# A change to a kernel

A Trainium2 kernel in Tile for eight cores. Each change is traced through the code before it is run; then its result is given, and at the end why.

## The inputs

From the reference program:

~~~python
kernel_name = 'mk_conv_attn_hybrid_d2_conv_nchw512_r2_44bffa'
~~~

The reference program's inputs, by name, type and shape, before any split over the cores:

~~~text
x: bfloat16 [4, 256, 32, 32]
L0_conv_wq: bfloat16 [32, 256]
L0_conv_wk: bfloat16 [32, 256]
L0_conv_wv: bfloat16 [256, 256]
L0_conv_gamma: bfloat16 [1]
L1_attn_gn_scale: bfloat16 [256]
L1_attn_gn_bias: bfloat16 [256]
L1_attn_w_qkv: bfloat16 [256, 768]
L1_attn_b_qkv: bfloat16 [768]
L1_attn_w_proj: bfloat16 [256, 256]
L1_attn_b_proj: bfloat16 [256]
L1_ffn_Wr: bfloat16 [256, 8]
L1_ffn_br: bfloat16 [8]
L1_ffn_W1: bfloat16 [8, 256, 1024]
L1_ffn_b1: bfloat16 [8, 1024]
L1_ffn_W2: bfloat16 [8, 1024, 256]
L1_ffn_b2: bfloat16 [8, 256]
~~~

## The kernel

This version passes the check below. Parts that the changes do not touch are left out, as marked.

~~~python
import numpy as np
from contextlib import ExitStack
from concourse import mybir, bass
from concourse.libnrt import PhysicalAddress, get_dma_mask_from_physical, logical_to_physical_core_id
from concourse.kernels.custom_comms.operand import DstId, remote_transfer
F32 = mybir.dt.float32
BF = mybir.dt.bfloat16
I32 = mybir.dt.int32
I16 = mybir.dt.int16
A = mybir.ActivationFunctionType
ALU = mybir.AluOpType
AX = mybir.AxisListType
PSUM = bass.MemoryType.PSUM
ET = mybir.EngineType
NG = 2
TG = 256
CAP = 64
NS = 8 * CAP
SAFE = 80.0
def input_shard_spec():
    return {"x": (("core_a", "core_b"), None, None, None)}
def bc(ap, axis, n):
    u = ap.unsqueeze(axis)
    shp = list(u.shape)
    shp[axis] = n
    return u.to_broadcast(shp)
def phys_of(arm, logical):
    return logical_to_physical_core_id(logical, arm.node_id_4, trn_type="TRN2")
def send(arm, dst_phys, remote_sem, src, dst, one=False):
    pa = PhysicalAddress.from_phys(dst_phys)
    mask = get_dma_mask_from_physical(arm.pa.phys, dst_phys)
    return remote_transfer(
        dst_ids=[DstId(rid=pa.rid, pnc=pa.pnc)],
        dma_engine_mask=mask & -mask if one else mask,
        remote_sem=remote_sem.sem, src=src, dst=dst)
def n_engines(src_phys, dst_phys):
    return bin(get_dma_mask_from_physical(src_phys, dst_phys)).count("1")
def kernel(tc, ins, outs):
    nc = tc.nc
    ins = {k: v[tuple(slice(None) for _ in v.shape)] for k, v in ins.items()}
    pid = nc.sync.partition_id()
    half = pid % 2
    GROUP = [list(range(8))]
    with ExitStack() as es:
        cp = es.enter_context(tc.tile_pool(name="const", bufs=1))
        wk = es.enter_context(tc.tile_pool(name="work", bufs=2))
        pp = es.enter_context(tc.tile_pool(name="pbuf", bufs=4))
        l0cm = tc.tile_pool(name="l0", bufs=1)
        lp = l0cm.__enter__()
        psS = es.enter_context(tc.tile_pool(name="psS", bufs=2, space=PSUM))
        psA = es.enter_context(tc.tile_pool(name="psA", bufs=2, space=PSUM))
        psG = es.enter_context(tc.tile_pool(name="psG", bufs=2, space=PSUM))
        es.enter_context(tc.manual_schedule(engines={ET.PE, ET.Activation, ET.DVE, ET.SP}))
        def S():
            return psS.tile([128, 2, 512], F32, name="S", tag="S")
        def ACC():
            return psA.tile([128, 512], F32, name="acc", tag="acc")
        def GEN(shape, dt=F32):
            return psG.tile(shape, dt, name="gen", tag="gen")
        mm = nc.tensor.matmul
        nc.scalar.preload_act_table_set("natural_log_exp_and_others")
        wqk_sb = cp.tile([64, 256], BF, name="wqk_sb")
        nc.scalar.dma_start(out=wqk_sb[0:32], in_=ins["L0_conv_wq"])
        nc.scalar.dma_start(out=wqk_sb[32:64], in_=ins["L0_conv_wk"])
        x_sb = lp.tile([128, 2, 1024], BF, name="x_sb")
# ... lines 66 to 68 left out
        wv_sb = cp.tile([128, 2, 256], BF, name="wv_sb")
        nc.scalar.dma_start(out=wv_sb[:], in_=ins["L0_conv_wv"].rearrange("(t p) c -> p t c", p=128))
        gam = cp.tile([128, 1], BF, name="gam")
        nc.scalar.dma_start(out=gam[:], in_=ins["L0_conv_gamma"].unsqueeze(0).to_broadcast([128, 1]))
        wqkv_sb = lp.tile([128, 2, 768], BF, name="wqkv_sb")
        nc.sync.dma_start(out=wqkv_sb[:], in_=ins["L1_attn_w_qkv"].rearrange("(t p) c -> p t c", p=128))
        gns = cp.tile([128, 2], BF, name="gns")
        gnb = cp.tile([128, 2], BF, name="gnb")
        nc.sync.dma_start(out=gns[:], in_=ins["L1_attn_gn_scale"].rearrange("(t p) -> p t", p=128))
        nc.sync.dma_start(out=gnb[:], in_=ins["L1_attn_gn_bias"].rearrange("(t p) -> p t", p=128))
        bq_sb = cp.tile([1, 768], BF, name="bq_sb")
        nc.sync.dma_start(out=bq_sb[:], in_=ins["L1_attn_b_qkv"].unsqueeze(0))
        wp_sb = cp.tile([128, 2, 256], BF, name="wp_sb")
        nc.sync.dma_start(out=wp_sb[:], in_=ins["L1_attn_w_proj"].rearrange("(t p) c -> p t c", p=128))
        bp_sb = cp.tile([1, 256], BF, name="bp_sb")
        nc.sync.dma_start(out=bp_sb[:], in_=ins["L1_attn_b_proj"].unsqueeze(0))
        br_sb = cp.tile([1, 8], BF, name="br_sb")
        nc.sync.dma_start(out=br_sb[:], in_=ins["L1_ffn_br"].unsqueeze(0))
        wr_sb = cp.tile([128, 2, 8], BF, name="wr_sb")
        nc.sync.dma_start(out=wr_sb[:], in_=ins["L1_ffn_Wr"].rearrange("(t p) c -> p t c", p=128))
        b1_sb = cp.tile([8, 1024], BF, name="b1_sb")
        nc.sync.dma_start(out=b1_sb[:], in_=ins["L1_ffn_b1"])
        b2_sb = cp.tile([8, 256], BF, name="b2_sb")
        nc.sync.dma_start(out=b2_sb[:], in_=ins["L1_ffn_b2"])
        W1 = [cp.tile([128, 2, 1024], BF, name=f"w1_{e}") for e in range(8)]
        W2 = [cp.tile([128, 8, 256], BF, name=f"w2_{e}") for e in range(8)]
        def load_w1(e):
            nc.sync.dma_start(out=W1[e][:], in_=ins["L1_ffn_W1"][e].rearrange("(t p) h -> p t h", p=128))
        def load_w2(e):
            nc.sync.dma_start(out=W2[e][:], in_=ins["L1_ffn_W2"][e].rearrange("(t p) c -> p t c", p=128))
        for e in range(7):
            load_w1(e)
        jmp = cp.tile([128, 128], F32, name="jmp")
        nc.gpsimd.iota(jmp[:], pattern=[[1, 128]], base=0, channel_multiplier=-1, allow_small_or_imprecise_dtypes=True)
        warm = cp.tile([128, 512], BF, name="warm")
        nc.vector.memset(warm[:], 0.0)
        onesb = cp.tile([128, 128], BF, name="onesb")
        nc.vector.memset(onesb[:], 1.0)
        quart = cp.tile([128, 1], BF, name="quart")
        nc.vector.memset(quart[:], 0.25)
        eps5 = cp.tile([128, 1], F32, name="eps5")
        nc.vector.memset(eps5[:], 1e-5)
        identb = cp.tile([128, 128], BF, name="identb")
        nc.vector.tensor_scalar(identb[:], jmp[:], 0.0, None, op0=ALU.is_equal)
        identf = cp.tile([128, 128], F32, name="identf")
        nc.vector.tensor_scalar(identf[:], jmp[:], 0.0, None, op0=ALU.is_equal)
        onesf = cp.tile([128, 128], F32, name="onesf")
        nc.vector.memset(onesf[:], 1.0)
        v0 = lp.tile([128, 8, 257], BF, name="v0")
        nc.gpsimd.memset(v0[:, :, 256:257], 1.0)
        mhalf = cp.tile([128, 2], F32, name="mhalf")
        nc.gpsimd.memset(mhalf[:], -0.5)
        jg = cp.tile([128, 16, 8], I32, name="jg")
        nc.gpsimd.iota(jg[:], pattern=[[8, 16], [0, 8]], base=0, channel_multiplier=-1)
        jgf = cp.tile([128, 128], F32, name="jgf")
        nc.gpsimd.tensor_copy(jgf[:], jg[:].rearrange("p a b -> p (a b)"))
        U = cp.tile([128, 128], BF, name="U")
        nc.gpsimd.tensor_scalar(U[:], jmp[:], 0.0, None, op0=ALU.is_gt)
        wr3 = lp.tile([128, 2, 3, 256], BF, name="wr3")
        for k in range(2):
            nc.gpsimd.tensor_copy(wr3[:, k].rearrange("p t (h d) -> p t h d", h=8), wqkv_sb[:, k].rearrange("p (h t d) -> p t h d", h=8, t=3))
        bq3 = cp.tile([1, 3, 256], BF, name="bq3")
        nc.gpsimd.tensor_copy(bq3[:].rearrange("p t (h d) -> p t h d", h=8), bq_sb[:].rearrange("p (h t d) -> p t h d", h=8, t=3))
        iot = cp.tile([128, NS], I16, name="iot")
        nc.gpsimd.iota(iot[:], pattern=[[1, NS]], base=1, channel_multiplier=0)
        eid = cp.tile([128, 8], F32, name="eid")
        nc.gpsimd.iota(eid[:], pattern=[[1, 8]], base=0, channel_multiplier=0, allow_small_or_imprecise_dtypes=True)
        eoff4 = cp.tile([1, 2, 2, 8], BF, name="eoff4")
        nc.gpsimd.memset(eoff4[:], 0.0)
        nc.gpsimd.iota(eoff4[:, 1], pattern=[[0, 2], [CAP, 8]], base=0, channel_multiplier=0, allow_small_or_imprecise_dtypes=True)
        one4 = cp.tile([1, 2, 2, 8], BF, name="one4")
        nc.gpsimd.memset(one4[:], 0.0)
        nc.gpsimd.memset(one4[:, 1], 1.0)
        Ee = cp.tile([8, 8, CAP], F32, name="Ee")
        nc.gpsimd.iota(Ee[:], pattern=[[1, 8], [0, CAP]], base=0, channel_multiplier=-1, allow_small_or_imprecise_dtypes=True)
        E = cp.tile([8, NS], BF, name="E")
        nc.gpsimd.tensor_scalar(E[:], Ee[:].rearrange("p a b -> p (a b)"), 0.0, None, op0=ALU.is_equal)
        v1 = cp.tile([128, 8, 8, 33], BF, name="v1")
        nc.gpsimd.memset(v1[:, :, :, 32:33], 1.0)
        hp_ = cp.tile([128, 4], F32, name="hp_")
        nc.gpsimd.iota(hp_[:], pattern=[[32, 4]], base=0, channel_multiplier=-1, allow_small_or_imprecise_dtypes=True)
        hlo = cp.tile([128, 4], F32, name="hlo")
        nc.gpsimd.tensor_scalar(hlo[:], hp_[:], 0.0, None, op0=ALU.is_le)
        hhi = cp.tile([128, 4], F32, name="hhi")
        nc.gpsimd.tensor_scalar(hhi[:], hp_[:], -32.0, None, op0=ALU.is_gt)
        hmask = cp.tile([128, 4], F32, name="hmask")
        nc.gpsimd.tensor_tensor(hmask[:], hlo[:], hhi[:], op=ALU.mult)
        pw = S()
        def dummy(n, i=0, w=512):
            for _ in range(n):
                mm(pw[:, i, 0:w], warm[:, 0:128], warm[:, 0:w], start=True, stop=True, skip_group_check=True)
# ... lines 160 to 163 left out
        wqT = cp.tile([128, 2, 4, 32], BF, name="wqT")
        wkT = cp.tile([128, 2, 4, 32], BF, name="wkT")
# ... lines 166 to 172 left out
        wvT = cp.tile([128, 2, 256], BF, name="wvT")
        nc.scalar.copy(wvT[:], pt2[:])
        dummy(1)
        qT0 = lp.tile([128, 1024], BF, name="qT0")
        kT0 = lp.tile([128, 512], BF, name="kT0")
        sa = S()
        for k in range(2):
            mm(sa[:, 0], wkT[:, k].rearrange("p a b -> p (a b)"), x_sb[:, k, 0:512], start=(k == 0), stop=(k == 1))
        for k in range(2):
            mm(sa[:, 1], wqT[:, k].rearrange("p a b -> p (a b)"), x_sb[:, k, 0:512], start=(k == 0), stop=(k == 1))
        gamf = cp.tile([128, 1], F32, name="gamf")
        nc.vector.tensor_copy(gamf[:], gam[:])
        nc.vector.tensor_copy(kT0[:], sa[:, 0])
        nc.scalar.copy(qT0[:, 0:512], sa[:, 1])
        gq0 = ACC()
        for k in range(2):
            mm(gq0[:], wqT[:, k].rearrange("p a b -> p (a b)"), x_sb[:, k, 512:1024], start=(k == 0), stop=(k == 1))
        nc.scalar.copy(qT0[:, 512:1024], gq0[:])
        def l0_scores(ip):
            s = S()
            for r in range(2):
                ib = 2 * ip + r
                rg = 32 * (ib % 4)
                mm(s[:, r], qT0[rg:rg + 32, ib * 128:(ib + 1) * 128], kT0[rg:rg + 32, :], start=True, stop=True)
            return s
        def l0_v(ip, eng):
            g = GEN([128, 2, 256])
            for r in range(2):
                ib = 2 * ip + r
                for k in range(2):
                    mm(g[:, r], x_sb[:, k, ib * 128:(ib + 1) * 128], wvT[:, k], start=(k == 0), stop=(k == 1))
            if eng is nc.scalar:
                nc.scalar.activation(v0[:, 2 * ip:2 * ip + 2, 0:256], g[:], A.Copy, scale=gamf[:])
            else:
                nc.vector.tensor_scalar(v0[:, 2 * ip:2 * ip + 2, 0:256], g[:], gamf[:], None, op0=ALU.mult)
        sqq = lp.tile([128, 1024], BF, name="sqq")
        sqk = lp.tile([128, 512], BF, name="sqk")
        nc.vector.tensor_tensor(sqk[:], kT0[:], kT0[:], op=ALU.mult)
        for ch in range(2):
# ... lines 212 to 219 left out
        nmx = wk.tile([128, 2], F32, name="nmx")
# ... lines 221 to 225 left out
        nm1 = wk.tile([2, 1], F32, name="nm1")
        nc.vector.tensor_reduce(nm1[:], pn2[0:2, 0:128], axis=AX.X, op=ALU.max)
        Ss.append(l0_scores(1))
        pn3 = ACC()
        mm(pn3[:, 0:1], onesf[0:2, :], nm1[:], start=True, stop=True)
        sh = wk.tile([128, 1], F32, name="sh")
        nc.vector.tensor_scalar(sh[:], pn3[:, 0:1], -0.5, SAFE, op0=ALU.mult, op1=ALU.add)
        shift0 = cp.tile([128, 1], F32, name="shift0")
        nc.vector.tensor_scalar(shift0[:], sh[:], 0.0, None, op0=ALU.min)
        l0_v(2, nc.vector)
        l0_v(3, nc.vector)
        xT = lp.tile([128, 4, 256], BF, name="xT")
# ... lines 238 to 242 left out
        g1 = cp.tile([128, 128], F32, name="g1")
        nc.vector.tensor_scalar(g1[:], jgf[:], 0.0, 1.0 / 8192, op0=ALU.is_le, op1=ALU.mult)
        Gm = cp.tile([128, 128], F32, name="Gm")
        nc.vector.scalar_tensor_tensor(Gm[:], jgf[:], -8.0, g1[:], op0=ALU.is_gt, op1=ALU.mult)
        gnsf = cp.tile([128, 2], F32, name="gnsf")
        nc.vector.tensor_copy(gnsf[:], gns[:])
        os_ = [ACC(), ACC(), GEN([128, 512]), GEN([128, 512])]
        for ip in range(4):
            P = pp.tile([128, 2, 512], BF, name="P", tag="P")
# ... lines 252 to 258 left out
        t0 = lp.tile([128, 4, 256], F32, name="t0")
        t1b = lp.tile([128, 4, 256], BF, name="t1b")
        sqt = lp.tile([128, 4, 256], BF, name="sqt")
        base = cp.tile([128, 4, 256], F32, name="base")
        sm = lp.tile([128, 4], F32, name="sm")
        ss = lp.tile([128, 4], F32, name="ss")
        den = lp.tile([128, 4], F32, name="den")
        deni = lp.tile([128, 4], F32, name="deni")
        junk = lp.tile([128, 256], BF, name="junk")
        pw = S()
        def den_of(jb):
            nc.vector.tensor_scalar(den[:, jb:jb + 1], os_[jb][:, 256:257], 1e-30, None, op0=ALU.max)
# ... lines 271 to 280 left out
        mean = lp.tile([128, 4], F32, name="mean")
        nc.vector.tensor_scalar(mean[:], sm[:], 1.0 / 256, None, op0=ALU.mult)
        msq = lp.tile([128, 4], F32, name="msq")
        nc.vector.tensor_tensor(msq[:], mean[:], mean[:], op=ALU.mult)
        var = lp.tile([128, 4], F32, name="var")
        nc.vector.scalar_tensor_tensor(var[:], ss[:], 1.0 / 256, msq[:], op0=ALU.mult, op1=ALU.subtract)
        dummy(13)
        rl = lp.tile([128, 4], F32, name="rl")
        nc.scalar.activation(rl[:], var[:], A.Ln, bias=eps5[:])
        rs = lp.tile([128, 4], F32, name="rs")
        nc.scalar.activation(rs[:], rl[:], A.Exp, scale=-0.5)
        nm2 = lp.tile([128, 4], F32, name="nm2")
# ... lines 293 to 301 left out
        r1 = lp.tile([128, 4], F32, name="r1")
        nc.vector.tensor_scalar(r1[:], rs[:], 1.0, None, op0=ALU.add)
        hTo = cp.tile([128, 1024], BF, name="hTo")
        hTp = cp.tile([128, 1024], BF, name="hTp")
        sto = cp.tile([128, 4], F32, name="sto")
        stp = cp.tile([128, 4], F32, name="stp")
# ... lines 308 to 330 left out
        gate = cp.tile([128, 4], F32, name="gate")
        nc.sync.dma_start(out=gate[:], in_=stp[:])
        wrf = cp.tile([128, 2, 8], F32, name="wrf")
# ... lines 334 to 339 left out
        cm = cp.tile([128, 8], F32, name="cm")
        nc.vector.tensor_scalar(cm[:], pm[:, 0:8], 1.0 / 256, None, op0=ALU.mult)
        brb = cp.tile([128, 8], F32, name="brb")
        nc.vector.tensor_copy(brb[:], pm[:, 8:16])
        wrc = cp.tile([128, 2, 8], F32, name="wrc")
        nc.vector.tensor_tensor(wrc[:], wrf[:], bc(cm[:], 1, 2), op=ALU.subtract)
        wr2 = cp.tile([128, 2, 2, 8], BF, name="wr2")
# ... lines 347 to 351 left out
        wpT = lp.tile([128, 2, 256], BF, name="wpT")
# ... lines 353 to 359 left out
        gmu = cp.tile([128, 2, 2], F32, name="gmu")
        nc.vector.tensor_copy(gmu[:], ggv)
        gb_ = cp.tile([128, 2], F32, name="gb_")
        nc.vector.scalar_tensor_tensor(gb_[:], gmu[:, :, 0], -1.0, gmu[:, :, 0], op0=ALU.mult, op1=ALU.mult)
        gvar = cp.tile([128, 2], F32, name="gvar")
        nc.vector.tensor_tensor(gvar[:], gb_[:], gmu[:, :, 1], op=ALU.add)
        gl_ = cp.tile([128, 2], F32, name="gl_")
        nc.scalar.activation(gl_[:], gvar[:], A.Ln, bias=eps5[:])
        grs = cp.tile([128, 2], F32, name="grs")
        nc.scalar.activation(grs[:], gl_[:], A.Exp, scale=-0.5)
        wpr = cp.tile([128, 2, 2, 8], BF, name="wpr")
        pwr = GEN([128, 2, 8])
# ... lines 372 to 376 left out
        W3 = cp.tile([128, 2, 3, 256], BF, name="W3")
        for k in range(2):
            nc.vector.tensor_scalar(W3[:, k, 0:2, 0:128], wr3[:, k, 0:2, 0:128], gnsf[:, k:k + 1], grs[:, k:k + 1], op0=ALU.mult, op1=ALU.mult)
        Aa = cp.tile([128, 2], F32, name="Aa")
        nc.gpsimd.tensor_tensor(Aa[:], gnsf[:], grs[:], op=ALU.mult)
        mA = cp.tile([128, 2], F32, name="mA")
        nc.gpsimd.tensor_tensor(mA[:], gmu[:, :, 0], Aa[:], op=ALU.mult)
        Bb = cp.tile([128, 2], BF, name="Bb")
        nc.gpsimd.tensor_tensor(Bb[:], gnb[:], mA[:], op=ALU.subtract)
        for k in range(2):
            nc.vector.tensor_scalar(W3[:, k, 2], wr3[:, k, 2], gnsf[:, k:k + 1], grs[:, k:k + 1], op0=ALU.mult, op1=ALU.mult)
        base2 = cp.tile([128, 2, 4, 256], BF, name="base2")
# ... lines 389 to 393 left out
        qm = [cp.tile([128, 4, 512], BF, name=f"qm{g}") for g in range(2)]
        kT = [cp.tile([128, 1024], BF, name=f"kT{g}") for g in range(2)]
        bqk = cp.tile([128, 6], F32, name="bqk")
        bqm = cp.tile([128, 4], F32, name="bqm")
        vbc = cp.tile([128, 2], BF, name="vbc")
        hTs = (hTo, hTp)
        def hview(ch, k, lo, n):
            return hTs[ch][:, k * 512 + lo:k * 512 + lo + n]
        def biases(g, ts):
            pb = GEN([128, 3])
            for t in ts:
                for k in range(2):
                    mm(pb[:, t:t + 1], wr3[:, k, t, g * 128:(g + 1) * 128], Bb[:, k:k + 1], start=(k == 0), stop=False, skip_group_check=True)
                mm(pb[:, t:t + 1], bq3[0:1, t, g * 128:(g + 1) * 128], onesb[0:1, 0:1], start=False, stop=True, skip_group_check=True)
            nc.vector.tensor_copy(bqk[:, 3 * g + ts[0]:3 * g + ts[-1] + 1], pb[:, ts[0]:ts[-1] + 1])
            if 2 in ts:
                nc.vector.tensor_copy(vbc[:, g:g + 1], pb[:, 2:3])
        def mask_q(g, gq, h, lo, n):
            nc.vector.tensor_scalar(qm[g][:, h, lo:lo + n], gq[:, lo:lo + n], bqk[:, 3 * g:3 * g + 1], hmask[:, h:h + 1], op0=ALU.add, op1=ALU.mult)
        def make_k(g, ch, eng):
            gk = GEN([128, 512])
            for k in range(2):
                mm(gk[:], W3[:, k, 1, g * 128:(g + 1) * 128], hview(ch, k, 0, 512), start=(k == 0), stop=(k == 1))
            dst = kT[g][:, ch * 512:(ch + 1) * 512]
            nc.vector.tensor_scalar(dst, gk[:], bqk[:, 3 * g + 1:3 * g + 2], None, op0=ALU.add)
        def make_v(ip):
            g = GEN([128, 2, 256])
            for r in range(2):
                b = 2 * ip + r
                for k in range(2):
                    mm(g[:, r], hview(b // 4, k, (b % 4) * 128, 128), W3[:, k, 2], start=(k == 0), stop=(k == 1))
            nc.vector.tensor_copy(v1[:, 2 * ip:2 * ip + 2, :, 0:32], g[:].rearrange("p a (h d) -> p a h d", h=8))
        sk = S()
        gq_ = ACC()
        for k in range(2):
            mm(sk[:, 0], W3[:, k, 1, 0:128], hview(0, k, 0, 512), start=(k == 0), stop=(k == 1))
        biases(0, (0, 1))
        for k in range(2):
            mm(gq_[:], W3[:, k, 0, 0:128], hview(0, k, 0, 512), start=(k == 0), stop=(k == 1))
        nc.vector.tensor_scalar(bqm[:], hmask[:], bqk[:, 0:1], None, op0=ALU.mult)
        for k in range(2):
            mm(sk[:, 1], W3[:, k, 1, 0:128], hview(1, k, 0, 512), start=(k == 0), stop=(k == 1))
        mask_q(0, gq_, 0, 0, TG)
        mask_q(0, gq_, 1, 0, TG)
        mask_q(0, gq_, 2, 0, TG)
        nc.scalar.activation(qm[0][:, 3, 0:TG], gq_[:, 0:TG], A.Identity, scale=hmask[:, 3:4], bias=bqm[:, 3:4])
        nc.scalar.activation(kT[0][:], sk[:].rearrange("p a b -> p (a b)"), A.Identity, bias=bqk[:, 1:2])
        for h in range(4):
            mask_q(0, gq_, h, TG, TG)
        for k in range(2):
            nc.vector.tensor_scalar(W3[:, k, 0:2, 128:256], wr3[:, k, 0:2, 128:256], gnsf[:, k:k + 1], grs[:, k:k + 1], op0=ALU.mult, op1=ALU.mult)
        nc.vector.tensor_copy(wpr[:, 0], pwr[:])
        nc.vector.tensor_tensor(wpr[:, 1], pwr[:], wpr[:, 0], op=ALU.subtract)
# ... lines 447 to 450 left out
        SCALE = float(1.0 / np.sqrt(32.0))
        prow = cp.tile([1, 256], BF, name="prow")
        prowc = cp.tile([128, 2], F32, name="prowc")
        baseT = cp.tile([128, 2, 2, 512], BF, name="baseT")
        lb = cp.tile([128, 4, 8], F32, name="lb")
        b1T = cp.tile([128, 8, 8], BF, name="b1T")
        b2bc = cp.tile([128, 4, 256], BF, name="b2bc")
        def prep():
            gq = GEN([128, 512])
            for k in range(2):
                mm(gq[:], W3[:, k, 0, 128:256], hview(0, k, 0, 512), start=(k == 0), stop=(k == 1))
            biases(1, (0, 1, 2))
            mask_q(1, gq, 0, 0, 512)
            mask_q(1, gq, 1, 0, 512)
# ... lines 465 to 467 left out
            mask_q(1, gq, 2, 0, 512)
            mask_q(1, gq, 3, 0, 512)
# ... lines 470 to 485 left out
            pwb = wk.tile([128, 2, 2, 8], BF, name="pwb")
            pwf = wk.tile([128, 2, 8], F32, name="pwf")
# ... lines 488 to 526 left out
        G = [dict(t=t) for t in range(NG)]
        for t in range(NG):
            G[t]["att"] = cp.tile([128, 2, 256], BF, name=f"att{t}")
            G[t]["attT"] = cp.tile([128, 2, 256], BF, name=f"attT{t}")
            G[t]["t2"] = cp.tile([128, 2, 256], F32, name=f"t2_{t}")
            G[t]["t2T"] = cp.tile([128, 2, 256], F32, name=f"t2T_{t}")
            G[t]["DT"] = cp.tile([128, 4, 256], BF, name=f"DT{t}")
            G[t]["ob"] = cp.tile([128, 2, 256], BF, name=f"ob{t}")
        l0cm.__exit__(None, None, None)
        lp2 = es.enter_context(tc.tile_pool(name="late", bufs=1, reuse_waits="tile"))
        for t in range(NG):
            G[t]["hpre"] = lp2.tile([128, 8, 8, CAP], BF, name=f"hpre{t}")
        gTs = lp2.tile([128, 8, 8, CAP], BF, name="gTs")
        every = lp2.tile([128, 7, 2, 2, 256], BF, name="every")
        def norm_group(t, g, ov):
            att = G[t]["att"]
            rc = wk.tile([128, 2, 4], F32, name="arc")
            nc.vector.reciprocal(rc[:], ov[:, :, :, 32])
            for nb in range(2):
                nc.vector.tensor_tensor(att[:, nb, g * 128:(g + 1) * 128].rearrange("p (h d) -> p h d", h=4), ov[:, nb, :, 0:32], bc(rc[:, nb], 2, 32), op=ALU.mult)
        def att_T(t, k):
            ga = GEN([128, 256], BF)
            for nb in range(2):
                nc.tensor.transpose(ga[:, nb * 128:(nb + 1) * 128], G[t]["att"][:, nb, k * 128:(k + 1) * 128], identb[:])
            nc.vector.tensor_copy(G[t]["attT"][:, k], ga[:])
        def front(t):
# ... lines 553 to 566 left out
            mv = wk.tile([128, 2, 2], F32, name="fmv")
            rs = wk.tile([128, 2], F32, name="frs")
            bs = wk.tile([128, 2, 6], F32, name="fbs")
# ... lines 570 to 575 left out
            ve = wk.tile([128, 2], F32, name="ve")
            nc.vector.tensor_scalar(ve[:], mv[:, :, 1], 1e-5, None, op0=ALU.add)
            nc.gpsimd.tensor_tensor(rs[:], ve[:], mhalf[:], op=ALU.pow)
            la = wk.tile([128, 2, 8], F32, name="la")
            nc.vector.tensor_tensor(la[:], gl[:], lb[:, 2 * t:2 * t + 2], op=ALU.add)
# ... lines 581 to 585 left out
            yield
            lg = wk.tile([128, 2, 8], F32, name="lg")
            for nb in range(2):
                nc.vector.scalar_tensor_tensor(lg[:, nb], la[:, nb], rs[:, nb:nb + 1], brb[:], op0=ALU.mult, op1=ALU.add)
            m8 = wk.tile([128, 2, 8], F32, name="m8")
            i8 = wk.tile([128, 2, 8], mybir.dt.uint32, name="i8")
            oh = wk.tile([128, 2, 8], BF, name="oh")
# ... lines 593 to 597 left out
            xt = wk.tile([128, 2, 256], BF, name="xt")
            for nb in range(2):
                nc.vector.tensor_scalar(xt[:, nb], t2[:, nb], mv[:, nb, 0:1], rs[:, nb:nb + 1], op0=ALU.subtract, op1=ALU.mult)
# ... lines 601 to 608 left out
            ohk = wk.tile([128, 2, 8], F32, name="ohk")
            nc.vector.scalar_tensor_tensor(ohk[:], gx[:, 0], float(CAP), oh[:], op0=ALU.is_lt, op1=ALU.mult)
            gx3 = wk.tile([128, 2, 8], F32, name="gx3")
            slot = wk.tile([128, 2], F32, name="slot")
            nc.vector.tensor_tensor(gx3[:], gx[:, 1], ohk[:], op=ALU.mult)
            nc.vector.tensor_reduce(slot[:], gx3[:], axis=AX.X, op=ALU.add)
            D = wk.tile([128, 2, NS], BF, name="D")
            for nb in range(2):
                nc.vector.tensor_scalar(D[:, nb], iot[:], slot[:, nb:nb + 1], None, op0=ALU.is_equal)
            yield
            xg = wk.tile([128, 2, NS], BF, name="xg")
            for k in range(2):
                g = GEN([128, NS])
                for nb in range(2):
                    mm(g[:], xt[:, nb, k * 128:(k + 1) * 128], D[:, nb], start=(nb == 0), stop=(nb == 1))
                if t == 1 and k == 1:
                    nc.scalar.copy(xg[:, k], g[:])
                else:
                    nc.vector.tensor_copy(xg[:, k], g[:])
                yield
            for c in range(2):
                nc.vector.scalar_tensor_tensor(t2T[:, c], gpT[:, c], prowc[:, c:c + 1], baseT[:, 0, c, t * TG:(t + 1) * TG], op0=ALU.add, op1=ALU.add)
            nc.gpsimd.tensor_tensor(t2T[:], t2T[:], baseT[:, 1, :, t * TG:(t + 1) * TG], op=ALU.add)
            d["xg"] = xg
            d["D"] = D
        def make_DT(t, eng):
            d = G[t]
            gd = GEN([128, 4, 256], BF)
            for sb in range(4):
                for nb in range(2):
                    nc.tensor.transpose(gd[:, sb, nb * 128:(nb + 1) * 128], d["D"][:, nb, sb * 128:(sb + 1) * 128], identb[:])
            if eng is nc.scalar:
                nc.scalar.copy(d["DT"][:], gd[:])
            else:
                nc.vector.tensor_copy(d["DT"][:], gd[:])
        def w1_all(t):
            make_DT(t, nc.vector)
            yield 1024
            d = G[t]
            for e in range(8):
                g = GEN([128, 8, CAP])
                for hb in range(8):
                    for k in range(2):
                        mm(g[:, hb], W1[e][:, k, hb * 128:(hb + 1) * 128], d["xg"][:, k, e * CAP:(e + 1) * CAP], start=(k == 0), stop=(k == 1), skip_group_check=True)
                nc.vector.tensor_tensor(d["hpre"][:, e], g[:], bc(b1T[:, :, e], 2, CAP), op=ALU.add)
                yield 1024
        def gelu_pair(t, p):
            nc.scalar.activation(gTs[:, 2 * p:2 * p + 2], G[t]["hpre"][:, 2 * p:2 * p + 2], A.Gelu)
        def w2_pair(t, p, gy, first):
            for hb in range(8):
                for r in range(2):
                    e = 2 * p + r
                    mm(gy[64 * r:64 * r + 64, :], gTs[:, e, hb], W2[e][:, hb], start=(hb == 0 and first), stop=(hb == 7), skip_group_check=True)
        def y_pair(t, p, Y, gz):
            for c in range(2):
                mm(gz[:, c], Y[:, c * 128:(c + 1) * 128], G[t]["DT"][:, p], start=(p == 0 and c == 0), stop=(p == 3), skip_group_check=True)
        def finish_group(t, gz):
            d = G[t]
            for c in range(2):
                nc.vector.tensor_tensor(d["ob"][:, c], gz[:, c], d["t2T"][:, c], op=ALU.add)
        steps = [(t, g, m) for t in range(NG) for g in range(2) for m in range(8)]
        def scores(i):
            t, g, m = steps[i]
            s = S()
            for r in range(2):
                mm(s[:, r].rearrange("p (h n) -> p h n", h=2), kT[g][:, m * 128:(m + 1) * 128], qm[g][:, 2 * r:2 * r + 2, t * TG:(t + 1) * TG], start=True, stop=True, skip_group_check=True)
            return s
        pend = [scores(0), scores(1)]
        fill = []
        ov = None
        def run_fill(n=1):
            cols = 0
            for _ in range(n):
                while fill:
                    try:
                        cols += next(fill[0]) or 0
                        break
                    except StopIteration:
                        fill.pop(0)
            return cols
        def late_norm(t, g, o):
            def gen():
                norm_group(t, g, o)
                yield
                if g == 0:
                    att_T(t, 0)
                    yield
            return gen()
        fill.append(prep())
        for i, (t, g, m) in enumerate(steps):
# ... lines 699 to 703 left out
            P = pp.tile([128, 4, TG], BF, name="P", tag="P")
# ... lines 705 to 710 left out
            if m == 7 and not (t == 1 and g == 1):
                fill.insert(0, late_norm(t, g, ov))
                if t == 0 and g == 1:
                    fill += [front(0), w1_all(0)]
            if i >= 1:
                run_fill(1)
        def back_steps(t, gz):
            gys = []
            for p in range(4):
                gy = ACC()
                w2_pair(t, p, gy[:, 0:256], True)
                Y = wk.tile([128, 256], BF, name="Y")
                nc.vector.tensor_tensor(Y[:], gy[:, 0:256], b2bc[:, p], op=ALU.add)
                gys.append(Y)
                yield
                y_pair(t, p, gys[p], gz)
                yield
        def w1_pair(t, p):
            d = G[t]
            s = S()
            sv = s[:].rearrange("p r (a b) -> p r a b", a=8)
            for r in range(2):
                e = 2 * p + r
                for hb in range(8):
                    for k in range(2):
                        mm(sv[:, r, hb], W1[e][:, k, hb * 128:(hb + 1) * 128], d["xg"][:, k, e * CAP:(e + 1) * CAP], start=(k == 0), stop=(k == 1), skip_group_check=True)
            nc.vector.tensor_tensor(d["hpre"][:, 2 * p:2 * p + 2], sv, bc(b1T[:, :, 2 * p:2 * p + 2].rearrange("p h e -> p e h"), 3, CAP), op=ALU.add)
            gelu_pair(t, p)
        norm_group(1, 1, ov)
        while fill:
            run_fill(1)
        for p in range(4):
            gelu_pair(0, p)
        pw = S()
        dummy(3)
        f1 = front(1)
        next(f1)
        dummy(1)
        next(f1)
        gz0 = S()
        gz0v = gz0[:, 0].rearrange("p (c n) -> p c n", c=2)
        b0 = back_steps(0, gz0v)
        next(f1)
        next(b0)
        next(f1)
        next(b0)
        next(b0)
        next(f1)
        next(b0)
        next(b0)
        next(f1)
        next(f1)
        next(b0)
        next(b0)
        for _ in f1:
            pass
        gz1 = S()
        gz1v = gz1[:, 0].rearrange("p (c n) -> p c n", c=2)
        b1 = back_steps(1, gz1v)
        w1_pair(1, 0)
        next(b0)
        finish_group(0, gz0v)
        make_DT(1, nc.scalar)
        w1_pair(1, 1)
        for p in range(4):
            next(b1)
            if p + 2 < 4:
                w1_pair(1, p + 2)
            next(b1, None)
        for _ in b1:
            pass
        finish_group(1, gz1v)
# ... lines 783 to 800 left out
~~~

## The check

Each version is built for the chip and then run in the instruction-level simulator with its race detector on. The run must end, and the outputs must be finite and agree with the reference within bounds. A version can fail by a data race, a semaphore race, a deadlock, NaN or inf, wrong values, a read of memory that it has not written, or a refusal by the build. The simulator fills memory that was never written with NaN and refuses most reads of bytes that still belong to an earlier tile. Tile gives a tile its slot at its first write; tiles of one tag take their slots in the order in which the code first writes them, while other ready work may be reordered; a deadlock over slots is found when the kernel is built.

## Change 1, to the kernel above

~~~diff
--- before.py
+++ after.py
@@ -105,15 +105,15 @@
         onesb = cp.tile([128, 128], BF, name="onesb")
         nc.vector.memset(onesb[:], 1.0)
         quart = cp.tile([128, 1], BF, name="quart")
-        nc.vector.memset(quart[:], 0.25)
+        nc.vector.memset(quart[:], 0.125)
         eps5 = cp.tile([128, 1], F32, name="eps5")
         nc.vector.memset(eps5[:], 1e-5)
         identb = cp.tile([128, 128], BF, name="identb")
         nc.vector.tensor_scalar(identb[:], jmp[:], 0.0, None, op0=ALU.is_equal)
         identf = cp.tile([128, 128], F32, name="identf")
         nc.vector.tensor_scalar(identf[:], jmp[:], 0.0, None, op0=ALU.is_equal)
-        onesf = cp.tile([128, 128], F32, name="onesf")
-        nc.vector.memset(onesf[:], 1.0)
+        nonef = cp.tile([2, 128], F32, name="nonef")
+        nc.vector.memset(nonef[:], -1.0)
         v0 = lp.tile([128, 8, 257], BF, name="v0")
         nc.gpsimd.memset(v0[:, :, 256:257], 1.0)
         mhalf = cp.tile([128, 2], F32, name="mhalf")
@@ -175,14 +175,15 @@
         dummy(1)
         qT0 = lp.tile([128, 1024], BF, name="qT0")
         kT0 = lp.tile([128, 512], BF, name="kT0")
+        gk0 = GEN([128, 512])
         sa = S()
         for k in range(2):
-            mm(sa[:, 0], wkT[:, k].rearrange("p a b -> p (a b)"), x_sb[:, k, 0:512], start=(k == 0), stop=(k == 1))
+            mm(gk0[:], wkT[:, k].rearrange("p a b -> p (a b)"), x_sb[:, k, 0:512], start=(k == 0), stop=(k == 1))
         for k in range(2):
             mm(sa[:, 1], wqT[:, k].rearrange("p a b -> p (a b)"), x_sb[:, k, 0:512], start=(k == 0), stop=(k == 1))
         gamf = cp.tile([128, 1], F32, name="gamf")
         nc.vector.tensor_copy(gamf[:], gam[:])
-        nc.vector.tensor_copy(kT0[:], sa[:, 0])
+        nc.vector.tensor_copy(kT0[:], gk0[:])
         nc.scalar.copy(qT0[:, 0:512], sa[:, 1])
         gq0 = ACC()
         for k in range(2):
@@ -225,13 +226,11 @@
         nc.tensor.transpose(pn2[0:2, 0:128], nmx[:], identf[:])
         nm1 = wk.tile([2, 1], F32, name="nm1")
         nc.vector.tensor_reduce(nm1[:], pn2[0:2, 0:128], axis=AX.X, op=ALU.max)
+        pn3 = ACC()
+        mm(pn3[:, 0:1], nonef[:], nm1[:], start=True, stop=True)
         Ss.append(l0_scores(1))
-        pn3 = ACC()
-        mm(pn3[:, 0:1], onesf[0:2, :], nm1[:], start=True, stop=True)
-        sh = wk.tile([128, 1], F32, name="sh")
-        nc.vector.tensor_scalar(sh[:], pn3[:, 0:1], -0.5, SAFE, op0=ALU.mult, op1=ALU.add)
         shift0 = cp.tile([128, 1], F32, name="shift0")
-        nc.vector.tensor_scalar(shift0[:], sh[:], 0.0, None, op0=ALU.min)
+        nc.vector.tensor_scalar(shift0[:], pn3[:, 0:1], SAFE, 0.0, op0=ALU.add, op1=ALU.min)
         l0_v(2, nc.vector)
         l0_v(3, nc.vector)
         xT = lp.tile([128, 4, 256], BF, name="xT")
@@ -378,13 +377,13 @@
         for k in range(2):
             nc.vector.tensor_scalar(W3[:, k, 0:2, 0:128], wr3[:, k, 0:2, 0:128], gnsf[:, k:k + 1], grs[:, k:k + 1], op0=ALU.mult, op1=ALU.mult)
         Aa = cp.tile([128, 2], F32, name="Aa")
-        nc.gpsimd.tensor_tensor(Aa[:], gnsf[:], grs[:], op=ALU.mult)
+        nc.vector.tensor_tensor(Aa[:], gnsf[:], grs[:], op=ALU.mult)
         mA = cp.tile([128, 2], F32, name="mA")
-        nc.gpsimd.tensor_tensor(mA[:], gmu[:, :, 0], Aa[:], op=ALU.mult)
+        nc.vector.tensor_tensor(mA[:], gmu[:, :, 0], Aa[:], op=ALU.mult)
+        nc.vector.tensor_scalar(W3[:, 0, 2], wr3[:, 0, 2], gnsf[:, 0:1], grs[:, 0:1], op0=ALU.mult, op1=ALU.mult)
         Bb = cp.tile([128, 2], BF, name="Bb")
-        nc.gpsimd.tensor_tensor(Bb[:], gnb[:], mA[:], op=ALU.subtract)
-        for k in range(2):
-            nc.vector.tensor_scalar(W3[:, k, 2], wr3[:, k, 2], gnsf[:, k:k + 1], grs[:, k:k + 1], op0=ALU.mult, op1=ALU.mult)
+        nc.vector.tensor_tensor(Bb[:], gnb[:], mA[:], op=ALU.subtract)
+        nc.vector.tensor_scalar(W3[:, 1, 2], wr3[:, 1, 2], gnsf[:, 1:2], grs[:, 1:2], op0=ALU.mult, op1=ALU.mult)
         base2 = cp.tile([128, 2, 4, 256], BF, name="base2")
         for jb in range(4):
             nc.gpsimd.tensor_scalar(base[:, jb], t0[:, jb], r1[:, jb:jb + 1], nm2[:, jb:jb + 1], op0=ALU.mult, op1=ALU.add)
@@ -394,7 +393,6 @@
         qm = [cp.tile([128, 4, 512], BF, name=f"qm{g}") for g in range(2)]
         kT = [cp.tile([128, 1024], BF, name=f"kT{g}") for g in range(2)]
         bqk = cp.tile([128, 6], F32, name="bqk")
-        bqm = cp.tile([128, 4], F32, name="bqm")
         vbc = cp.tile([128, 2], BF, name="vbc")
         hTs = (hTo, hTp)
         def hview(ch, k, lo, n):
@@ -408,8 +406,11 @@
             nc.vector.tensor_copy(bqk[:, 3 * g + ts[0]:3 * g + ts[-1] + 1], pb[:, ts[0]:ts[-1] + 1])
             if 2 in ts:
                 nc.vector.tensor_copy(vbc[:, g:g + 1], pb[:, 2:3])
-        def mask_q(g, gq, h, lo, n):
-            nc.vector.tensor_scalar(qm[g][:, h, lo:lo + n], gq[:, lo:lo + n], bqk[:, 3 * g:3 * g + 1], hmask[:, h:h + 1], op0=ALU.add, op1=ALU.mult)
+        qt_ = [cp.tile([128, 512], BF, name=f"qt{g}") for g in range(2)]
+        def mask_q(g, gq, lo, n):
+            nc.vector.tensor_scalar(qt_[g][:, lo:lo + n], gq[:, lo:lo + n], bqk[:, 3 * g:3 * g + 1], None, op0=ALU.add)
+            for h in range(4):
+                nc.vector.tensor_scalar(qm[g][:, h, lo:lo + n], qt_[g][:, lo:lo + n], hmask[:, h:h + 1], None, op0=ALU.mult)
         def make_k(g, ch, eng):
             gk = GEN([128, 512])
             for k in range(2):
@@ -423,23 +424,20 @@
                 for k in range(2):
                     mm(g[:, r], hview(b // 4, k, (b % 4) * 128, 128), W3[:, k, 2], start=(k == 0), stop=(k == 1))
             nc.vector.tensor_copy(v1[:, 2 * ip:2 * ip + 2, :, 0:32], g[:].rearrange("p a (h d) -> p a h d", h=8))
-        sk = S()
+        gk_ = [GEN([128, 512]), ACC()]
         gq_ = ACC()
         for k in range(2):
-            mm(sk[:, 0], W3[:, k, 1, 0:128], hview(0, k, 0, 512), start=(k == 0), stop=(k == 1))
+            mm(gq_[:], W3[:, k, 0, 0:128], hview(0, k, 0, 512), start=(k == 0), stop=(k == 1))
+        for k in range(2):
+            mm(gk_[0][:], W3[:, k, 1, 0:128], hview(0, k, 0, 512), start=(k == 0), stop=(k == 1))
         biases(0, (0, 1))
         for k in range(2):
-            mm(gq_[:], W3[:, k, 0, 0:128], hview(0, k, 0, 512), start=(k == 0), stop=(k == 1))
-        nc.vector.tensor_scalar(bqm[:], hmask[:], bqk[:, 0:1], None, op0=ALU.mult)
-        for k in range(2):
-            mm(sk[:, 1], W3[:, k, 1, 0:128], hview(1, k, 0, 512), start=(k == 0), stop=(k == 1))
-        mask_q(0, gq_, 0, 0, TG)
-        mask_q(0, gq_, 1, 0, TG)
-        mask_q(0, gq_, 2, 0, TG)
-        nc.scalar.activation(qm[0][:, 3, 0:TG], gq_[:, 0:TG], A.Identity, scale=hmask[:, 3:4], bias=bqm[:, 3:4])
-        nc.scalar.activation(kT[0][:], sk[:].rearrange("p a b -> p (a b)"), A.Identity, bias=bqk[:, 1:2])
-        for h in range(4):
-            mask_q(0, gq_, h, TG, TG)
+            mm(gk_[1][:], W3[:, k, 1, 0:128], hview(1, k, 0, 512), start=(k == 0), stop=(k == 1))
+        dummy(3)
+        mask_q(0, gq_, 0, TG)
+        for ch in range(2):
+            nc.scalar.activation(kT[0][:, ch * 512:(ch + 1) * 512], gk_[ch][:], A.Identity, bias=bqk[:, 1:2])
+        mask_q(0, gq_, TG, TG)
         for k in range(2):
             nc.vector.tensor_scalar(W3[:, k, 0:2, 128:256], wr3[:, k, 0:2, 128:256], gnsf[:, k:k + 1], grs[:, k:k + 1], op0=ALU.mult, op1=ALU.mult)
         nc.vector.tensor_copy(wpr[:, 0], pwr[:])
@@ -460,13 +458,10 @@
             for k in range(2):
                 mm(gq[:], W3[:, k, 0, 128:256], hview(0, k, 0, 512), start=(k == 0), stop=(k == 1))
             biases(1, (0, 1, 2))
-            mask_q(1, gq, 0, 0, 512)
-            mask_q(1, gq, 1, 0, 512)
+            mask_q(1, gq, 0, 512)
             yield
             make_k(1, 0, nc.vector)
             yield
-            mask_q(1, gq, 2, 0, 512)
-            mask_q(1, gq, 3, 0, 512)
             make_k(1, 1, nc.vector)
             yield
             biases(0, (2,))
@@ -573,16 +568,25 @@
                 nc.vector.bn_stats(bs[:, nb], t2[:, nb])
             for nb in range(2):
                 nc.vector.bn_aggr(mv[:, nb], bs[:, nb])
+            la = wk.tile([128, 2, 8], F32, name="la")
+            nc.vector.tensor_tensor(la[:], gl[:], lb[:, 2 * t:2 * t + 2], op=ALU.add)
             ve = wk.tile([128, 2], F32, name="ve")
             nc.vector.tensor_scalar(ve[:], mv[:, :, 1], 1e-5, None, op0=ALU.add)
             nc.gpsimd.tensor_tensor(rs[:], ve[:], mhalf[:], op=ALU.pow)
-            la = wk.tile([128, 2, 8], F32, name="la")
-            nc.vector.tensor_tensor(la[:], gl[:], lb[:, 2 * t:2 * t + 2], op=ALU.add)
+            xt = wk.tile([128, 2, 256], BF, name="xt")
+            for nb in range(2):
+                nc.gpsimd.tensor_scalar(xt[:, nb], t2[:, nb], mv[:, nb, 0:1], rs[:, nb:nb + 1], op0=ALU.subtract, op1=ALU.mult)
             yield
             gpT = GEN([128, 2, 256])
             for c in range(2):
                 for k in range(2):
                     mm(gpT[:, c], wp_sb[:, k, c * 128:(c + 1) * 128], attT[:, k], start=(k == 0), stop=(k == 1), skip_group_check=True)
+            if t == 0:
+                for c in range(2):
+                    nc.vector.tensor_scalar(t2T[:, c], gpT[:, c], prowc[:, c:c + 1], None, op0=ALU.add)
+            else:
+                for c in range(2):
+                    nc.scalar.activation(t2T[:, c], gpT[:, c], A.Identity, bias=prowc[:, c:c + 1])
             yield
             lg = wk.tile([128, 2, 8], F32, name="lg")
             for nb in range(2):
@@ -595,9 +599,6 @@
             for nb in range(2):
                 nc.vector.max_index(i8[:, nb], m8[:, nb], lg[:, nb])
             nc.vector.tensor_tensor(oh[:], bc(eid[:], 1, 2), i8[:, :, 0:1].to_broadcast([128, 2, 8]), op=ALU.is_equal)
-            xt = wk.tile([128, 2, 256], BF, name="xt")
-            for nb in range(2):
-                nc.vector.tensor_scalar(xt[:, nb], t2[:, nb], mv[:, nb, 0:1], rs[:, nb:nb + 1], op0=ALU.subtract, op1=ALU.mult)
             yield
             gx = GEN([128, 2, 2, 8])
             gxf = gx[:].rearrange("p i n e -> p (i n e)")
@@ -615,22 +616,22 @@
             D = wk.tile([128, 2, NS], BF, name="D")
             for nb in range(2):
                 nc.vector.tensor_scalar(D[:, nb], iot[:], slot[:, nb:nb + 1], None, op0=ALU.is_equal)
+            nc.gpsimd.tensor_tensor(t2T[:], t2T[:], baseT[:, 0, :, t * TG:(t + 1) * TG], op=ALU.add)
+            nc.gpsimd.tensor_tensor(t2T[:], t2T[:], baseT[:, 1, :, t * TG:(t + 1) * TG], op=ALU.add)
             yield
             xg = wk.tile([128, 2, NS], BF, name="xg")
+            gs = [GEN([128, NS]), GEN([128, NS])]
             for k in range(2):
-                g = GEN([128, NS])
                 for nb in range(2):
-                    mm(g[:], xt[:, nb, k * 128:(k + 1) * 128], D[:, nb], start=(nb == 0), stop=(nb == 1))
-                if t == 1 and k == 1:
-                    nc.scalar.copy(xg[:, k], g[:])
-                else:
-                    nc.vector.tensor_copy(xg[:, k], g[:])
-                yield
-            for c in range(2):
-                nc.vector.scalar_tensor_tensor(t2T[:, c], gpT[:, c], prowc[:, c:c + 1], baseT[:, 0, c, t * TG:(t + 1) * TG], op0=ALU.add, op1=ALU.add)
-            nc.gpsimd.tensor_tensor(t2T[:], t2T[:], baseT[:, 1, :, t * TG:(t + 1) * TG], op=ALU.add)
+                    mm(gs[k][:], xt[:, nb, k * 128:(k + 1) * 128], D[:, nb], start=(nb == 0), stop=(nb == 1))
+            nc.vector.tensor_copy(xg[:, 0], gs[0][:])
+            if t == 1:
+                nc.scalar.copy(xg[:, 1], gs[1][:])
+            else:
+                nc.vector.tensor_copy(xg[:, 1], gs[1][:])
             d["xg"] = xg
             d["D"] = D
+            yield
         def make_DT(t, eng):
             d = G[t]
             gd = GEN([128, 4, 256], BF)
@@ -641,17 +642,25 @@
                 nc.scalar.copy(d["DT"][:], gd[:])
             else:
                 nc.vector.tensor_copy(d["DT"][:], gd[:])
+        def w1_mm(t, e, g, bias):
+            d = G[t]
+            for hb in range(8):
+                if bias:
+                    mm(g[:, hb], b1_sb[:, hb * 128:(hb + 1) * 128], E[:, e * CAP:(e + 1) * CAP], start=True, stop=False, skip_group_check=True)
+                for k in range(2):
+                    mm(g[:, hb], W1[e][:, k, hb * 128:(hb + 1) * 128], d["xg"][:, k, e * CAP:(e + 1) * CAP], start=(k == 0 and not bias), stop=(k == 1), skip_group_check=True)
         def w1_all(t):
-            make_DT(t, nc.vector)
-            yield 1024
-            d = G[t]
             for e in range(8):
                 g = GEN([128, 8, CAP])
-                for hb in range(8):
-                    for k in range(2):
-                        mm(g[:, hb], W1[e][:, k, hb * 128:(hb + 1) * 128], d["xg"][:, k, e * CAP:(e + 1) * CAP], start=(k == 0), stop=(k == 1), skip_group_check=True)
-                nc.vector.tensor_tensor(d["hpre"][:, e], g[:], bc(b1T[:, :, e], 2, CAP), op=ALU.add)
-                yield 1024
+                w1_mm(t, e, g, False)
+                nc.vector.tensor_tensor(G[t]["hpre"][:, e], g[:], bc(b1T[:, :, e], 2, CAP), op=ALU.add)
+                w1_done.append(e)
+                yield
+        def w1_gelu(t, e):
+            s = S()
+            g = s[:, 0].rearrange("p (a b) -> p a b", a=8)
+            w1_mm(t, e, g, True)
+            nc.scalar.activation(gTs[:, e], g, A.Gelu)
         def gelu_pair(t, p):
             nc.scalar.activation(gTs[:, 2 * p:2 * p + 2], G[t]["hpre"][:, 2 * p:2 * p + 2], A.Gelu)
         def w2_pair(t, p, gy, first):
@@ -675,6 +684,7 @@
             return s
         pend = [scores(0), scores(1)]
         fill = []
+        w1_done = []
         ov = None
         def run_fill(n=1):
             cols = 0
@@ -686,6 +696,12 @@
                     except StopIteration:
                         fill.pop(0)
             return cols
+        def spaced(gen, gaps):
+            for n in gaps:
+                next(gen, None)
+                for _ in range(n):
+                    yield
+            yield from gen
         def late_norm(t, g, o):
             def gen():
                 norm_group(t, g, o)
@@ -711,75 +727,77 @@
             if m == 7 and not (t == 1 and g == 1):
                 fill.insert(0, late_norm(t, g, ov))
                 if t == 0 and g == 1:
-                    fill += [front(0), w1_all(0)]
+                    fill += [spaced(front(0), (1, 1, 3, 1, 2)), w1_all(0)]
             if i >= 1:
-                run_fill(1)
-        def back_steps(t, gz):
-            gys = []
-            for p in range(4):
-                gy = ACC()
-                w2_pair(t, p, gy[:, 0:256], True)
-                Y = wk.tile([128, 256], BF, name="Y")
-                nc.vector.tensor_tensor(Y[:], gy[:, 0:256], b2bc[:, p], op=ALU.add)
-                gys.append(Y)
-                yield
-                y_pair(t, p, gys[p], gz)
-                yield
+                run_fill(1 if i % 8 != 1 or i < 8 else 2)
+        Ys = [[lp2.tile([128, 256], BF, name=f"Y{t}{p}") for p in range(4)] for t in range(NG)]
+        def w2_Y(t, p):
+            gy = ACC()
+            w2_pair(t, p, gy[:, 0:256], True)
+            nc.vector.tensor_tensor(Ys[t][p][:], gy[:, 0:256], b2bc[:, p], op=ALU.add)
         def w1_pair(t, p):
             d = G[t]
             s = S()
             sv = s[:].rearrange("p r (a b) -> p r a b", a=8)
             for r in range(2):
-                e = 2 * p + r
-                for hb in range(8):
-                    for k in range(2):
-                        mm(sv[:, r, hb], W1[e][:, k, hb * 128:(hb + 1) * 128], d["xg"][:, k, e * CAP:(e + 1) * CAP], start=(k == 0), stop=(k == 1), skip_group_check=True)
+                w1_mm(t, 2 * p + r, sv[:, r], False)
             nc.vector.tensor_tensor(d["hpre"][:, 2 * p:2 * p + 2], sv, bc(b1T[:, :, 2 * p:2 * p + 2].rearrange("p h e -> p e h"), 3, CAP), op=ALU.add)
             gelu_pair(t, p)
         norm_group(1, 1, ov)
-        while fill:
-            run_fill(1)
+        left = [e for e in range(8) if e not in w1_done]
+        full = [p for p in range(4) if 2 * p not in left and 2 * p + 1 not in left]
+        for p in full:
+            gelu_pair(0, p)
+        half = [e for e in w1_done if e // 2 not in full]
+        for e in half:
+            nc.scalar.activation(gTs[:, e], G[0]["hpre"][:, e], A.Gelu)
+        w2q = list(full)
+        def more_w1(n):
+            for _ in range(n):
+                if left:
+                    e = left.pop(0)
+                    w1_gelu(0, e)
+                    if e % 2:
+                        w2q.append(e // 2)
+        def more_w2(n):
+            for _ in range(n):
+                if w2q:
+                    w2_Y(0, w2q.pop(0))
+        f1 = front(1)
+        more_w1(2)
+        next(f1)
+        more_w1(1)
+        next(f1)
+        make_DT(0, nc.scalar)
+        more_w1(2)
+        next(f1)
+        more_w1(8)
+        more_w2(1)
+        next(f1)
+        more_w2(1)
+        next(f1)
+        more_w2(1)
+        next(f1)
+        more_w2(4)
+        w1_pair(1, 0)
+        gz0 = GEN([128, 2, 256])
         for p in range(4):
-            gelu_pair(0, p)
-        pw = S()
-        dummy(3)
-        f1 = front(1)
-        next(f1)
-        dummy(1)
-        next(f1)
-        gz0 = S()
-        gz0v = gz0[:, 0].rearrange("p (c n) -> p c n", c=2)
-        b0 = back_steps(0, gz0v)
-        next(f1)
-        next(b0)
-        next(f1)
-        next(b0)
-        next(b0)
-        next(f1)
-        next(b0)
-        next(b0)
-        next(f1)
-        next(f1)
-        next(b0)
-        next(b0)
-        for _ in f1:
-            pass
-        gz1 = S()
-        gz1v = gz1[:, 0].rearrange("p (c n) -> p c n", c=2)
-        b1 = back_steps(1, gz1v)
-        w1_pair(1, 0)
-        next(b0)
-        finish_group(0, gz0v)
+            y_pair(0, p, Ys[0][p], gz0)
+        w1_pair(1, 1)
         make_DT(1, nc.scalar)
-        w1_pair(1, 1)
-        for p in range(4):
-            next(b1)
-            if p + 2 < 4:
-                w1_pair(1, p + 2)
-            next(b1, None)
-        for _ in b1:
-            pass
-        finish_group(1, gz1v)
+        w2_Y(1, 0)
+        finish_group(0, gz0)
+        gz1 = GEN([128, 2, 256])
+        w1_pair(1, 2)
+        w2_Y(1, 1)
+        y_pair(1, 0, Ys[1][0], gz1)
+        w1_pair(1, 3)
+        w2_Y(1, 2)
+        y_pair(1, 1, Ys[1][1], gz1)
+        w2_Y(1, 3)
+        y_pair(1, 2, Ys[1][2], gz1)
+        y_pair(1, 3, Ys[1][3], gz1)
+        finish_group(1, gz1)
         ovw = outs[0].rearrange("b (k p) h w -> p b k (h w)", p=128)
         with tc.collective(replica_groups=GROUP, shared_outs=[every[:]], sems=14, stream="out") as cc:
             for t in range(NG):
~~~

### Trace

1. The diff, in order.
 - `quart` memset goes from 0.25 to 0.125; `onesf` [128,128] is replaced by `nonef` [2,128] holding -1.
 - Layer-0 K moves from `sa[:, 0]` (tag S) to `gk0` (tag gen).
 - `pn3` is written before `l0_scores(1)`; `sh` goes away and `shift0` becomes one instruction.
 - `Aa`, `mA`, `Bb` move from GpSimd to VectorE, interleaved with `W3[:, k, 2]`.
 - `bqm` goes; `mask_q` gains the staging tiles `qt_`.
 - `sk` (tag S) is replaced by `gk_ = [GEN(...), ACC()]`; `dummy(3)` is added after the K and Q products.
 - `prep` loses its second pair of `mask_q` calls.
 - `front`: `la`, `xt`, `t2T` and `gs` are moved or restructured.
 - `w1_mm`, `w1_gelu`, `spaced`, `w1_done`, `Ys` and `w2_Y` are added, and the tail is rewritten.

2. Shift arithmetic. Before, `shift0` was min(-0.5·pn3 + 80, 0) with `quart` 0.25 and ones. Now pn3 is negated by `nonef` and the half sits in `quart`: 0.5·0.25 = 0.125, exact in BF. The tensor_scalar adds SAFE and takes the minimum with 0.0. The matmul has K=2: `nonef[:]` on partitions 0..1 against `nm1` [2,1]. Uses of `quart` in lines 212 to 225 are left out, so only the printed algebra closes: the two forms are equal.

3. `gk0`. It is written by two matmuls with start at k=0 and read by `tensor_copy(kT0[:], gk0[:])`. `sa` now has only half 1 written and only half 1 read. No unwritten PSUM is read there.

4. `Aa`, `mA`, `Bb` on VectorE. All operands are SBUF tiles; `gnsf`, `grs`, `gmu` and `gnb` are written earlier under those names. `Bb` is read by `biases` afterwards. Tile tracks the dependencies, so the engine change needs no wait written by hand.

5. Slots of tag gen around `gk_`. The pool line is `psG = ... bufs=2`, and `GEN` always uses the tag "gen", so two such tiles can hold slots at once. Which gen tiles are live at this point?
 - `pwr = GEN([128, 2, 8])` is created before `W3`. Its writer is among left-out lines (372 to 376 follow its creation), but its readers are printed: `nc.vector.tensor_copy(wpr[:, 0], pwr[:])` and `tensor_tensor(wpr[:, 1], pwr[:], wpr[:, 0], ...)`. No printed line between `gk_` and these reads writes `pwr`, so its write precedes `gk_`. It holds one slot until the second of these reads.
 - `gk_[0]` is first written by `mm(gk_[0][:], W3[:, k, 1, 0:128], ...)`. It takes the second slot. Its only reader is `nc.scalar.activation(kT[0][:, ch * 512:...], gk_[ch][:], A.Identity, bias=bqk[:, 1:2])` with ch=0.
 - `biases(0, (0, 1))` then does `pb = GEN([128, 3])` and writes `pb[:, 0:1]` by matmul. That is a third gen tile.

6. Can either holder be released before `pb` is written?
 - For `gk_[0]`: the activation takes `bqk[:, 1:2]` as its bias. The columns 0..1 of `bqk` are written only by `nc.vector.tensor_copy(bqk[:, 0:2], pb[:, 0:2])`. So this release needs `pb` to be written already. That is a cycle in the data alone, whatever the schedule.
 - For `pwr`: the `wpr` copy does not itself depend on `pb`. In VectorE's written order, however, it stands after the `bqk` copy, `mask_q(0, gq_, 0, TG)` (five instructions, the first reading `bqk[:, 0:1]`), `mask_q(0, gq_, TG, TG)` and the `W3[..., 128:256]` scalings.
 - The context is `tc.manual_schedule(engines={ET.PE, ET.Activation, ET.DVE, ET.SP})`, naming VectorE. Its name and engine list indicate that VectorE keeps the written order. The Trainium skill states that the VectorE queue is strict FIFO, so once emitted in this order the `wpr` copy cannot pass the blocked `bqk` copy.

7. The chain in full. PE: the first matmul into `pb` waits for a gen slot. Slot one waits for the `wpr` reads, behind the `bqk` copy on VectorE, which waits for `pb`. Slot two waits for the ACT read of `gk_[0]`, which needs `bqk`, hence `pb`. Neither slot can come free. The version before held only `pwr` and `pb` under gen here, since K lay in `sk` under tag S: two tiles for two slots. The change makes it three.

8. Could `gk_[0]` get its slot after `pb` instead? First writes of one tag go in code order, and the `gk_[0]` matmuls stand before the call to `biases`. The order is `pwr`, `gk_[0]`, `pb`; this closes that escape. `gk_[1]` and `gq_` are ACC tiles, two for two slots, and do not add to the gen count.

9. Remaining places, briefly.
 - `mask_q` now adds the bias and rounds to BF before a 0/1 mask: the masked value is the same rounding.
 - `w1_mm` with bias: `b1_sb` is [8, 1024] and `E` [8, NS] is one-hot, so K=8 adds b1 of expert e. The start on each hb clears bits of the bank but not data, and each hb group is finished before the next starts.
 - `front`: `gpT` is now consumed before its yield. The two `gs` tiles fill both gen slots, but their reads need no later gen tile. Front's opening lines are partly left out, so how many gen tiles they hold is not settled.
 - Number of `next(f1)` calls: six, against seven before; front loses one yield in its xg loop, which agrees.
 - `half = [...]` overwrites `half = pid % 2`; whether left-out output lines read it later cannot be seen.

10. Weighing. The gen cycle of steps 5 to 7 arises before the attention steps and, with VectorE in written order, does not depend on timing. It is a slot wait of the kind detected while the kernel is being built. The only doubt is whether the scheduler could hoist the `wpr` copies over the `bqk` copy, which the manual schedule speaks against. The `half` name is a lesser, later suspicion. The forecast is a deadlock over the slots of tag gen.

Verdict before the run: it deadlocks (chance of passing: 6 in 100).

### Result

The version deadlocked.

~~~text
concourse.bass_interp.DeadlockException: Deadlock detected!
Tile gen_1616 (needed by I-1617, InstMatmult from kernel.py::404) is waiting for a slot of tag 'gen' (without tag= or offset=, a tile's tag is its name) of pool 'psG' (bufs=2); all of that tag's slots are held by gen_1562, gen_1609.
If the tiles on a line above must be live at the same time, raise bufs= for their tag or give some of them another tag.
Core 0, ins I-1618, InstMatmult from kernel.py::404 deadlocked waiting for instruction I-1617, InstMatmult from kernel.py::404 to start in instruction I-1618
Core 0, ins I-1619, InstMatmult from kernel.py::405 deadlocked waiting for instruction I-1618, InstMatmult from kernel.py::404 to start in instruction I-1619
Core 0, ins I-1620, InstMatmult from kernel.py::404 deadlocked waiting for instruction I-1619, InstMatmult from kernel.py::405 to start in instruction I-1620
Core 0, ins I-1621, InstMatmult from kernel.py::404 deadlocked waiting for instruction I-1619, InstMatmult from kernel.py::405 to start in instruction I-1621
Core 0, ins I-1621, InstMatmult from kernel.py::404 deadlocked waiting for instruction I-1620, InstMatmult from kernel.py::404 to start in instruction I-1621
Core 0, ins I-1622, InstMatmult from kernel.py::405 deadlocked waiting for instruction I-1621, InstMatmult from kernel.py::404 to start in instruction I-1622
Core 0, ins I-1622, InstMatmult from kernel.py::405 deadlocked waiting for instruction I-1619, InstMatmult from kernel.py::405 to start in instruction I-1622
Core 0, ins I-1623, InstTensorCopy from kernel.py::406 deadlocked waiting for instruction I-1622, InstMatmult from kernel.py::405 to complete in instruction I-1623
Core 0, ins I-1623, InstTensorCopy from kernel.py::406 deadlocked waiting for instruction I-1619, InstMatmult from kernel.py::405 to complete in instruction I-1623
Core 0, ins I-1624, InstMatmult from kernel.py::435 deadlocked waiting for instruction I-1622, InstMatmult from /opt
~~~

## Trying a fix

Steps 5 to 7 found it: gen_1616 is `pb` of `biases(0, (0, 1))` and gen_1609 is `gk_[0]`. gen_1562 is likely `pwr`, whose writer is left out. The message is cut. Reading `pwr` into `wpr` before `gk_` frees one slot without needing `bqk`.

~~~diff
--- before.py
+++ after.py
@@ -425,4 +425,6 @@
                     mm(g[:, r], hview(b // 4, k, (b % 4) * 128, 128), W3[:, k, 2], start=(k == 0), stop=(k == 1))
             nc.vector.tensor_copy(v1[:, 2 * ip:2 * ip + 2, :, 0:32], g[:].rearrange("p a (h d) -> p a h d", h=8))
+        nc.vector.tensor_copy(wpr[:, 0], pwr[:])
+        nc.vector.tensor_tensor(wpr[:, 1], pwr[:], wpr[:, 0], op=ALU.subtract)
         gk_ = [GEN([128, 512]), ACC()]
         gq_ = ACC()
@@ -441,6 +443,4 @@
         for k in range(2):
             nc.vector.tensor_scalar(W3[:, k, 0:2, 128:256], wr3[:, k, 0:2, 128:256], gnsf[:, k:k + 1], grs[:, k:k + 1], op0=ALU.mult, op1=ALU.mult)
-        nc.vector.tensor_copy(wpr[:, 0], pwr[:])
-        nc.vector.tensor_tensor(wpr[:, 1], pwr[:], wpr[:, 0], op=ALU.subtract)
         for e in range(8):
             if e == 7:
~~~

VectorE now finishes both reads of `pwr` before the `bqk` copy, so `pb` takes that slot while `gk_[0]` keeps the other: two tiles for two slots. The values in `wpr` do not change. The rewritten tail may hide a second fault: left-out lines may read the rebound `half`, and the six `next(f1)` calls need one yield in front's left-out opening, which the old seven calls imply. A pass is likelier. Chance of passing: 80 in 100.

The patched version passed the check.

The run confirms that moving the two `wpr` reads ahead of `gk_` cures the cycle; the patched version was not run on a chip. The rest of change 1 stays. The first `pb` matmul now waits for both reads. The doubts about `half` and the yields did not come true. The old seven calls imply a left-out yield, but not one "in front's left-out opening".

## Why change 1 failed

The rule that decides is that tag `gen` has two slots and a slot comes free only after its tile's last reader, while VectorE keeps the written order under `tc.manual_schedule`. Of the first part, the two slots are in the pool line and the message. The second is read from the context's name and engine list, and the pass bears it out: the patch changes only where the two reads stand in the written order. Before the change, K lay in `sk = S()`, so here `gen` held only `pwr` and `pb`, and the late `wpr` reads did no harm.

On a chip. The build stops while the instructions are being ordered, so no program exists and nothing reaches a chip.

The trace in hindsight. Steps 5 to 8 decided it, and the forecast of a deadlock over tag `gen` came true. The counts of step 9 hold: the old tail calls `next(f1)` seven times and then drains with `for _ in f1`, the new one calls it six times with no drain, and `front` loses one of its two yields in the xg loop. Step 5 placed the write of `pwr` in left-out lines; the pass of the patched version, which reads `pwr` before `gk_`, bears out that it comes earlier. The `half` doubt of steps 9 and 10 came to nothing: the patched version keeps that assignment and passes. Step 10's doubt about hoisting is settled by the message, in which both slots are still held.

To carry over. When a tile moves from one PSUM tag to another, count the tiles of the new tag live at each later first write against `bufs`, and, where they would exceed it, check that at least one holder's last reader can run before the waiting tile is written, both by its data and by its place in its engine's written order.
